# A change to a kernel

A Trainium2 kernel in Tile for eight cores. Each change is traced through the code before it is run; then its result is given, and at the end why.

## The inputs

From the reference program:

~~~python
kernel_name = 'mk_xattn_seq_d1_seqx_r4_04629a'
~~~

The reference program's inputs, by name, type and shape, before any split over the cores:

~~~text
x: bfloat16 [4, 1024, 256]
ctx_1024: bfloat16 [4, 77, 256]
L0_xattn_sa_ln_g: bfloat16 [256]
L0_xattn_sa_ln_b: bfloat16 [256]
L0_xattn_sa_in_w: bfloat16 [768, 256]
L0_xattn_sa_in_b: bfloat16 [768]
L0_xattn_sa_out_w: bfloat16 [256, 256]
L0_xattn_sa_out_b: bfloat16 [256]
L0_xattn_ca_q_ln_g: bfloat16 [256]
L0_xattn_ca_q_ln_b: bfloat16 [256]
L0_xattn_ca_kv_ln_g: bfloat16 [256]
L0_xattn_ca_kv_ln_b: bfloat16 [256]
L0_xattn_ca_in_w: bfloat16 [768, 256]
L0_xattn_ca_in_b: bfloat16 [768]
L0_xattn_ca_out_w: bfloat16 [256, 256]
L0_xattn_ca_out_b: bfloat16 [256]
L0_xattn_moe_ln_g: bfloat16 [256]
L0_xattn_moe_ln_b: bfloat16 [256]
L0_xattn_router_w: bfloat16 [8, 256]
L0_xattn_router_b: bfloat16 [8]
L0_xattn_e_fc1_w: bfloat16 [8, 1024, 256]
L0_xattn_e_fc1_b: bfloat16 [8, 1024]
L0_xattn_e_fc2_w: bfloat16 [8, 256, 1024]
L0_xattn_e_fc2_b: bfloat16 [8, 256]
~~~

## The kernel

This version passes the check below.

~~~python
import concourse.bass as bass
import concourse.tile as tile
from concourse import mybir
from concourse.masks import make_identity
BF = mybir.dt.bfloat16
F32 = mybir.dt.float32
U32 = mybir.dt.uint32
ACT = mybir.ActivationFunctionType
ALU = mybir.AluOpType
AX = mybir.AxisListType
P = 128
D = 256
S = 1024
OWN = 512
H = 16
NE = 8
FF = 1024
KC = 77
PRE = "L0_xattn_"
def input_shard_spec():
    b = ("core_a", "core_b")
    return {"x": (b, None, None), "ctx_1024": (b, None, None)}
def kernel(tc, ins, outs):
    nc = tc.nc
    w = {k[len(PRE):]: v for k, v in ins.items() if k.startswith(PRE)}
    with (
        tc.sbuf_pool(name="const", bufs=1) as cp,
        tc.sbuf_pool(name="work", bufs=2) as wp,
        tc.psum_pool(name="psum", bufs=1) as pp,
    ):
        Kernel(nc, tc, ins, w, outs[0], cp, wp, pp).run()
class SaUnit:
    def __init__(self, k, t, hq, kc):
        self.k, self.t, self.hq, self.kc = k, t, hq, kc
    def scores(self):
        k, kc = self.k, self.kc
        self.sc = k.big()
        for b in range(2):
            k.nc.tensor.matmul(self.sc[:, b, :].rearrange("p (h q) -> p h q", h=4), k.kT[:, self.hq, kc * P:(kc + 1) * P],
                               k.qM[:, self.hq, 4 * b:4 * b + 4, self.t * P:(self.t + 1) * P], start=True, stop=True)
    def exp(self):
        self.ex = self.k.wp.tile([P, 2, 512], BF, name="ex", tag="ex", bufs=4)
        self.k.nc.scalar.activation(self.ex[:], self.sc[:], ACT.Exp, scale=0.25)
    def av(self):
        k, kc, hq = self.k, self.kc, self.hq
        e = self.ex[:].rearrange("p a b -> p (a b)")
        if kc == 0:
            k.sa_acc = k.acc((P, 8, 32))
            k.nc.tensor.matmul(k.sa_acc[:].rearrange("p a b -> p (a b)"), k.zero[0:1, 0:P], k.zero[0:1, 0:256], start=True, stop=False)
        for h in range(8):
            k.nc.tensor.matmul(k.sa_acc[:, h, 0:17], e[:, h * P:(h + 1) * P], k.V[:, kc, hq * 8 + h, :], start=False, stop=kc == 7 and h == 7)
        if kc == 7:
            k.normalize(0, self.t, hq, k.sa_acc, k.a_tok)
            if hq == 1:
                k.side.append(k.chain(self.t))
class CaUnit:
    def __init__(self, k, t, hq, q2T):
        self.k, self.t, self.hq, self.q2T, self.done = k, t, hq, q2T, False
    def scores(self):
        k = self.k
        self.sc = k.big()
        f = self.sc[:].rearrange("p a b -> p (a b)")
        for h in range(8):
            k.nc.tensor.matmul(f[:KC, h * P:(h + 1) * P], k.k2M[:, self.hq, h, :], self.q2T[:, self.hq, :], start=True, stop=True)
    def exp(self):
        self.ex = self.k.wp.tile([P, 2, 512], BF, name="ex", tag="ex", bufs=4)
        self.k.nc.scalar.activation(self.ex[:KC], self.sc[:KC], ACT.Exp, scale=0.25)
    def av(self):
        k = self.k
        acc = k.misc((P, 8, 32))
        e = self.ex[:].rearrange("p a b -> p (a b)")
        for h in range(8):
            k.nc.tensor.matmul(acc[:, h, 0:17], e[:KC, h * P:(h + 1) * P], k.V2[:KC, self.hq * 8 + h, :], start=True, stop=True)
        k.normalize(1, self.t, self.hq, acc, k.a2_tok)
        self.done = True
class Kernel:
    def __init__(self, nc, tc, ins, w, out, cp, wp, pp):
        self.nc, self.tc, self.ins, self.w, self.out = nc, tc, ins, w, out
        self.cp, self.wp, self.pp = cp, wp, pp
        self.halves = pp.tile([P, 2, 256], F32, name="halves")
        self.turn = 0
    def big(self, shape=(P, 2, 512), dt=F32):
        return self.pp.tile(list(shape), dt, name="big", tag="big", bufs=3)
    def acc(self, shape=(P, 512), dt=F32):
        return self.pp.tile(list(shape), dt, name="acc", tag="acc", bufs=1)
    def misc(self, shape=(P, 256), dt=F32):
        self.turn = 1 - self.turn
        a = self.halves[:, self.turn, :]
        n = 1
        for d in shape[1:]:
            n *= d
        if dt != F32:
            a = a.bitcast(dt)
        a = a[0:shape[0], 0:n]
        if len(shape) == 3:
            a = a.rearrange("p (a b) -> p a b", a=shape[1])
        return a
    def const(self, shape, dt, name):
        return self.cp.tile(list(shape), dt, name=name)
    def run(self):
        self.load()
        E = mybir.EngineType
        with self.tc.manual_schedule(engines={E.PE, E.Activation, E.DVE, E.Pool}):
            self.start()
            self.attention()
            self.moe()
            self.gather()
    def load(self):
        nc, w = self.nc, self.w
        const = self.const
        x, ctx = self.ins["x"], self.ins["ctx_1024"]
        self.xs = const([P, 8, D], BF, "xs")
        self.vecE = const([3, D], BF, "vecE")
        self.vecL = const([7, D], BF, "vecL")
        self.wT = {nm: const([P, 2, 3 * D], BF, f"{nm}_wT") for nm in ("sa", "ca")}
        self.woT = {nm: const([P, 2, D], BF, f"{nm}_woT") for nm in ("sa", "ca")}
        self.bc = {}
        for nm in ("sa", "ca"):
            self.bc[nm, "v"] = const([P, D], BF, f"{nm}_vb")
            self.bc[nm, "o"] = const([P, D], BF, f"{nm}_ob")
        self.rb = const([P, NE], BF, "rb")
        self.rw = const([NE, D], BF, "rw")
        self.b1 = const([64, P], BF, "b1")
        self.b2 = const([NE, D], BF, "b2")
        self.cx = const([P, D], BF, "cx")
        self.w1T = const([P, NE, 2, FF], BF, "w1T")
        self.w2T = const([P, NE, 8, D], BF, "w2T")
        for i, k in enumerate(("sa_ln_g", "sa_ln_b")):
            nc.scalar.dma_start(out=self.vecE[i:i + 1, :], in_=w[k][:].unsqueeze(0))
        nc.scalar.dma_start(out=self.vecE[2:3, :], in_=w["sa_in_b"][0:256].unsqueeze(0))
        nc.scalar.preload_act_table_set("natural_log_exp_and_others")
        dma = nc.sync.dma_start
        for hf in range(2):
            dma(out=self.xs[:, hf * 4:(hf + 1) * 4, :], in_=x[0, hf * 512:(hf + 1) * 512, :].rearrange("(t p) d -> p t d", p=P))
        nc.sync.dma_start_transpose(self.wT["sa"][:], w["sa_in_w"][:, :])
        dma(out=self.bc["sa", "v"][:], in_=w["sa_in_b"][512:768].partition_broadcast(P))
        dma(out=self.cx[:KC, :], in_=ctx[0, :, :])
        for i, k in enumerate(("ca_q_ln_g", "ca_q_ln_b", "ca_kv_ln_g", "ca_kv_ln_b", "moe_ln_g", "moe_ln_b")):
            dma(out=self.vecL[i:i + 1, :], in_=w[k][:].unsqueeze(0))
        dma(out=self.vecL[6:7, :], in_=w["ca_in_b"][0:256].unsqueeze(0))
        nc.sync.dma_start_transpose(self.wT["ca"][:], w["ca_in_w"][:, :])
        dma(out=self.bc["ca", "v"][:], in_=w["ca_in_b"][512:768].partition_broadcast(P))
        dma(out=self.bc["sa", "o"][:], in_=w["sa_out_b"][:].partition_broadcast(P))
        dma(out=self.bc["ca", "o"][:], in_=w["ca_out_b"][:].partition_broadcast(P))
        nc.sync.dma_start_transpose(self.woT["sa"][:], w["sa_out_w"][:, :])
        nc.sync.dma_start_transpose(self.woT["ca"][:], w["ca_out_w"][:, :])
        dma(out=self.rb[:], in_=w["router_b"][:].partition_broadcast(P))
        dma(out=self.rw[:], in_=w["router_w"][:, :])
        dma(out=self.b1[:], in_=w["e_fc1_b"][:, :].rearrange("e (c p) -> (e c) p", p=P))
        dma(out=self.b2[:], in_=w["e_fc2_b"][:, :])
        for e in range(NE):
            nc.sync.dma_start_transpose(self.w1T[:, e], w["e_fc1_w"][e, :, :])
            nc.sync.dma_start_transpose(self.w2T[:, e], w["e_fc2_w"][e, :, :])
    def start(self):
        nc, const = self.nc, self.const
        pid = nc.partition_id()
        self.half = half = pid % 2
        self.ident = const([P, P], BF, "ident")
        make_identity(nc, self.ident[:])
        self.eps = const([P, 1], F32, "eps")
        nc.gpsimd.memset(self.eps[:], 1e-5)
        self.mask = const([P, 8], F32, "mask")
        nc.gpsimd.memset(self.mask[:], 1.0)
        nc.gpsimd.affine_select(out=self.mask[:], in_=self.mask[:], pattern=[[-16, 8]], compare_op=ALU.is_ge, fill=0.0, base=0, channel_multiplier=1)
        nc.gpsimd.affine_select(out=self.mask[:], in_=self.mask[:], pattern=[[16, 8]], compare_op=ALU.is_ge, fill=0.0, base=15, channel_multiplier=-1)
        self.V = const([P, 8, H, 17], BF, "V")
        nc.gpsimd.memset(self.V[:, :, :, 16:17], 1.0)
        self.V2 = const([P, H, 17], BF, "V2")
        nc.gpsimd.memset(self.V2[:, :, 16:17], 1.0)
        self.zero = const([P, 512], BF, "zero")
        nc.vector.memset(self.zero[:], 0.0)
        xh = const([P, 8, D], BF, "xh")
        nst = const([P, 8, 2], F32, "nst")
        mv = const([P, 8, 2], F32, "mv0")
        rs = const([P, 8], F32, "rs0")
        junk = const([P, D], F32, "junk")
        hT = self.hT = const([P, 2, S], BF, "hT")
        lnE = self.lnE = const([P, 2, 3], F32, "lnE")
        self.kT = const([P, 2, S], BF, "kT")
        self.qc = const([P, 2, OWN], BF, "qc")
        self.qM = const([P, 2, 8, OWN], BF, "qM")
        warm = self.big()
        for i in range(10):
            nc.tensor.matmul(warm[:, i % 2, :], self.zero[:, 0:P], self.zero[:], start=True, stop=True)
        def act_stats(t):
            nc.scalar.activation(junk[:], self.xs[:, t, :], ACT.Identity, scale=-1.0 / D, accum_out=nst[:, t, 0:1])
            nc.scalar.activation(junk[:], self.xs[:, t, :], ACT.Square, bias=nst[:, t, 0:1], accum_out=nst[:, t, 1:2])
        def xhat(t):
            if t < 6:
                nc.vector.tensor_scalar(xh[:, t, :], self.xs[:, t, :], mv[:, t, 0:1], rs[:, t:t + 1], ALU.subtract, ALU.mult)
            else:
                nc.vector.tensor_scalar(xh[:, t, :], self.xs[:, t, :], nst[:, t, 0:1], rs[:, t:t + 1], ALU.add, ALU.mult)
        def tr_half(hf):
            ps = self.big((P, 2, 512), BF)
            for t in range(4):
                for dc in range(2):
                    nc.tensor.transpose(ps[:, dc, t * P:(t + 1) * P], xh[:, hf * 4 + t, dc * P:(dc + 1) * P], self.ident[:])
            return ps
        def evac_half(hf, ps):
            dst = hT[:, :, hf * 512:(hf + 1) * 512]
            nc.vector.tensor_scalar(dst[:, 0], ps[:, 0, :], lnE[:, 0, 0:1], lnE[:, 0, 1:2], ALU.mult, ALU.add)
            nc.scalar.activation(dst[:, 1], ps[:, 1, :], ACT.Identity, scale=lnE[:, 1, 0:1], bias=lnE[:, 1, 1:2])
        act_stats(6)
        self.stats_many([self.xs[:, t, :] for t in range(4)], [mv[:, t, :] for t in range(4)])
        self.rstd(rs[:, 0:4], mv[:, 0:4, 1])
        act_stats(7)
        ps = self.misc((P, 2, 4), BF)
        for dc in range(2):
            nc.tensor.transpose(ps[:, dc, 0:3], self.vecE[:, dc * P:(dc + 1) * P], self.ident[:3, :3])
        self.stats_many([self.xs[:, t, :] for t in (4, 5)], [mv[:, t, :] for t in (4, 5)])
        self.rstd(rs[:, 4:6], mv[:, 4:6, 1])
        self.rstd(rs[:, 6:8], nst[:, 6:8, 1], scale=1.0 / D)
        for t in range(4):
            xhat(t)
        nc.vector.tensor_copy(lnE[:], ps[:, :, 0:3])
        p0 = tr_half(0)
        xhat(4)
        xhat(5)
        evac_half(0, p0)
        xhat(6)
        xhat(7)
        p1 = tr_half(1)
        evac_half(1, p1)
        k0 = self.k_mm(0, 0, self.big())
        self.q_proj(0, 0, 256)
        k1 = self.k_mm(0, 1, self.big())
        nc.scalar.activation(self.kT[:, 0, 0:512], k0[:, 0, :], ACT.Copy)
        self.q_mask(0, 0, 256, range(0, 6))
        for h in range(6, 8):
            nc.scalar.activation(self.qM[:, 0, h, 0:256], self.qc[:, 0, 0:256], ACT.Copy, scale=self.mask[:, h:h + 1])
        nc.vector.tensor_copy(self.kT[:, 0, 512:1024], k1[:, 0, :])
        self.xbo = const([P, 4, D], F32, "xbo")
        for t in range(4):
            nc.gpsimd.tensor_tensor(self.xbo[:, t, :], self.xs[:, bass.ds(half * 4 + t, 1), :].rearrange("p a d -> p (a d)"), self.bc["sa", "o"][:], ALU.add)
    def stats_many(self, xs, mvs):
        sts = []
        for xa in xs:
            st = self.wp.tile([P, 6], F32, name="st", tag="st", bufs=8)
            self.nc.vector.bn_stats(st[:], xa)
            sts.append(st)
        for st, mv in zip(sts, mvs):
            self.nc.vector.bn_aggr(mv, st[:])
    def stats(self, xa, mv, p=P):
        st = self.wp.tile([P, 6], F32, name="st", tag="st", bufs=8)
        self.nc.vector.bn_stats(st[:p], xa)
        self.nc.vector.bn_aggr(mv, st[:p])
    def rstd(self, r, var, scale=1.0, p=P):
        self.nc.scalar.activation(r, var, ACT.Ln, bias=self.eps[:p, 0:1], scale=scale)
        self.nc.scalar.activation(r, r, ACT.Exp, scale=-0.5)
    def k_mm(self, g, hf, ps):
        for dc in range(2):
            self.nc.tensor.matmul(ps[:, 0, :], self.wT["sa"][:, dc, D + g * P:D + (g + 1) * P], self.hT[:, dc, hf * 512:(hf + 1) * 512], start=dc == 0, stop=dc == 1)
        return ps
    def k_proj(self, g, c0):
        ps = self.misc()
        for dc in range(2):
            self.nc.tensor.matmul(ps[:], self.wT["sa"][:, dc, D + g * P:D + (g + 1) * P], self.hT[:, dc, c0:c0 + 256], start=dc == 0, stop=dc == 1)
        self.nc.vector.tensor_copy(self.kT[:, g, c0:c0 + 256], ps[:])
    def q_proj(self, g, c0, n):
        nc = self.nc
        ps = self.misc()
        for dc in range(2):
            nc.tensor.matmul(ps[:, :n], self.wT["sa"][:, dc, g * P:(g + 1) * P], self.hT[:, dc, bass.ds(self.half * OWN + c0, n)], start=dc == 0, stop=dc == 1)
        nc.vector.tensor_scalar(self.qc[:, g, c0:c0 + n], ps[:, :n], self.lnE[:, g, 2:3], None, ALU.add)
    def q_mask(self, g, c0, n, heads):
        for h in heads:
            self.nc.vector.tensor_scalar(self.qM[:, g, h, c0:c0 + n], self.qc[:, g, c0:c0 + n], self.mask[:, h:h + 1], None, ALU.mult)
    def v_proj(self, kt):
        nc = self.nc
        ps = self.misc()
        for dc in range(2):
            nc.tensor.matmul(ps[:, :D], self.hT[:, dc, kt * P:(kt + 1) * P], self.wT["sa"][:, dc, 2 * D:3 * D], start=dc == 0, stop=dc == 1)
        nc.vector.tensor_tensor(self.V[:, kt, :, 0:16], ps[:, :D].rearrange("p (h r) -> p h r", r=16),
                                self.bc["sa", "v"][:].rearrange("p (h r) -> p h r", r=16), ALU.add)
    def background(self):
        nc, const = self.nc, self.const
        for kt in range(2, 8):
            yield lambda: self.v_proj(kt)
        for c0 in range(0, S, 256):
            yield lambda: self.k_proj(1, c0)
        yield lambda: self.q_proj(1, 0, 256)
        yield lambda: self.q_mask(1, 0, 256, range(4))
        yield lambda: self.q_mask(1, 0, 256, range(4, 8))
        self.lnL = const([P, 2, 7], F32, "lnL")
        def vecs():
            ps = self.misc((P, 2, 8), BF)
            for dc in range(2):
                nc.tensor.transpose(ps[:, dc, 0:7], self.vecL[:, dc * P:(dc + 1) * P], self.ident[:7, :7])
            nc.vector.tensor_copy(self.lnL[:], ps[:, :, 0:7])
        yield vecs
        ch = const([P, D], BF, "ch")
        cT = const([P, 2, KC], BF, "cT")
        cmv = const([P, 2], F32, "cmv")
        crs = const([P, 1], F32, "crs")
        yield lambda: self.stats(self.cx[:KC, :], cmv[:KC, :], KC)
        def ctx_x():
            self.rstd(crs[:KC], cmv[:KC, 1:2], p=KC)
            nc.vector.tensor_scalar(ch[:KC, :], self.cx[:KC, :], cmv[:KC, 0:1], crs[:KC, 0:1], ALU.subtract, ALU.mult)
        yield ctx_x
        def ctx_t():
            ps = self.misc((P, 2, KC + 3), BF)
            for dc in range(2):
                nc.tensor.transpose(ps[:, dc, :KC], ch[:KC, dc * P:(dc + 1) * P], self.ident[:KC, :KC])
            for dc in range(2):
                nc.vector.tensor_scalar(cT[:, dc, :], ps[:, dc, :KC], self.lnL[:, dc, 2:3], self.lnL[:, dc, 3:4], ALU.mult, ALU.add)
        yield ctx_t
        kc2 = const([P, 2, KC], BF, "kc2")
        self.k2M = const([P, 2, 8, KC], BF, "k2M")
        def ctx_k():
            ps = self.misc((P, 2, 128))
            for g in range(2):
                for dc in range(2):
                    nc.tensor.matmul(ps[:, g, :KC], self.wT["ca"][:, dc, D + g * P:D + (g + 1) * P], cT[:, dc, :], start=dc == 0, stop=dc == 1)
            nc.vector.tensor_copy(kc2[:], ps[:, :, :KC])
        yield ctx_k
        def ctx_v():
            ps = self.misc()
            for dc in range(2):
                nc.tensor.matmul(ps[:KC, :D], cT[:, dc, :], self.wT["ca"][:, dc, 2 * D:3 * D], start=dc == 0, stop=dc == 1)
            nc.vector.tensor_tensor(self.V2[:KC, :, 0:16], ps[:KC, :D].rearrange("p (h r) -> p h r", r=16),
                                    self.bc["ca", "v"][:KC, :].rearrange("p (h r) -> p h r", r=16), ALU.add)
        yield ctx_v
        def k2mask(g):
            for h in range(8):
                nc.vector.tensor_scalar(self.k2M[:, g, h, :], kc2[:, g, :], self.mask[:, h:h + 1], None, ALU.mult)
        yield lambda: k2mask(0)
        yield lambda: k2mask(1)
        self.rwT = const([P, 2, NE], BF, "rwT")
        self.b1T = const([P, 64], F32, "b1T")
        def small():
            ps = self.misc((P, 128), BF)
            for dc in range(2):
                nc.tensor.transpose(ps[:, dc * NE:(dc + 1) * NE], self.rw[:, dc * P:(dc + 1) * P], self.ident[:NE, :NE])
            nc.tensor.transpose(ps[:, 64:128], self.b1[:, :], self.ident[:64, :64])
            nc.vector.tensor_copy(self.rwT[:], ps[:, 0:2 * NE].rearrange("p (c e) -> p c e", c=2))
            nc.vector.tensor_copy(self.b1T[:], ps[:, 64:128])
        yield small
        self.iota8 = const([P, NE], F32, "iota8")
        nc.gpsimd.iota(self.iota8[:], [[1, NE]], base=0, channel_multiplier=0, allow_small_or_imprecise_dtypes=True)
        yield lambda: self.q_proj(0, 256, 256)
        yield lambda: self.q_proj(1, 256, 256)
        for g in range(2):
            for hh in range(4):
                yield lambda: self.q_mask(g, 256, 256, range(2 * hh, 2 * hh + 2))
    def attention(self):
        nc, const = self.nc, self.const
        for nm, dt in (("x2", F32), ("x2o", F32), ("x3", F32), ("h3", BF)):
            setattr(self, nm, const([P, 4, D], dt, nm))
        self.h3T = const([P, 2, OWN], BF, "h3T")
        self.a_tok = const([P, 4, H, 16], BF, "a_tok")
        self.a2_tok = const([P, 4, H, 16], BF, "a2_tok")
        self.gate = const([P, 4, NE], F32, "gate")
        self.den = const([P, 2, 4, H], F32, "den")
        self.rcp = const([P, 2, 4, H], F32, "rcp")
        order = ((0, 0), (1, 0), (0, 1), (1, 1), (2, 0), (2, 1), (3, 0), (3, 1))
        self.stream = [SaUnit(self, t, hq, kc) for t, hq in order for kc in range(8)]
        self.stream.reverse()
        self.urgent = []
        self.side = [self.background()]
        self.fifo = []
        for i in range(3):
            self.issue()
            if i < 2:
                self.v_proj(i)
        while self.fifo or self.side:
            if self.fifo:
                u = self.fifo.pop(0)
                u.exp()
                self.issue()
                u.av()
            for g in list(self.side):
                step = next(g, None)
                if step is None:
                    self.side.remove(g)
                else:
                    step()
            if not self.fifo:
                self.issue()
    def issue(self):
        if self.urgent:
            u = self.urgent.pop(0)
        elif self.stream:
            u = self.stream.pop()
        else:
            return
        u.scores()
        self.fifo.append(u)
    def normalize(self, which, t, hq, acc, dst):
        nc = self.nc
        den = self.den[:, which, t, hq * 8:hq * 8 + 8]
        rcp = self.rcp[:, which, t, hq * 8:hq * 8 + 8]
        nc.vector.reciprocal(rcp, acc[:, :, 16])
        nc.vector.tensor_tensor(dst[:, t, hq * 8:hq * 8 + 8, :], acc[:, :, 0:16], rcp.unsqueeze(2).broadcast_to([P, 8, 16]), ALU.mult)
        nc.vector.tensor_copy(den, acc[:, :, 16])
    def chain(self, t):
        nc, wp = self.nc, self.wp
        st = {}
        q0 = t * P
        def tr(src):
            ps = self.misc((P, 2, P), BF)
            for dc in range(2):
                nc.tensor.transpose(ps[:, dc, :], src[:, dc * P:(dc + 1) * P], self.ident[:])
            st["ps"] = ps
        def tr_a(src):
            tr(src[:, t].rearrange("p h r -> p (h r)"))
            aT = wp.tile([P, 2, P], BF, name="aT", tag="aT", bufs=2)
            nc.vector.tensor_copy(aT[:], st["ps"][:])
            st["aT"] = aT
        def outp(nm, res, dst):
            ps = self.misc((P, D))
            for dc in range(2):
                nc.tensor.matmul(ps[:], st["aT"][:, dc, :], self.woT[nm][:, dc, :], start=dc == 0, stop=dc == 1)
            nc.vector.tensor_tensor(dst[:, t, :], ps[:], res[:, t, :], ALU.add)
            mv = wp.tile([P, 2], F32, name="mv", tag="mv", bufs=2)
            self.stats(dst[:, t, :], mv[:])
            st["mv"] = mv
        def xhat(src):
            r = wp.tile([P, 1], F32, name="rstd", tag="rstd", bufs=2)
            self.rstd(r[:], st["mv"][:, 1:2])
            xh = wp.tile([P, D], BF, name="xhc", tag="xhc", bufs=2)
            nc.vector.tensor_scalar(xh[:], src[:, t, :], st["mv"][:, 0:1], r[:], ALU.subtract, ALU.mult)
            st["xh"] = xh
        def tr_h(dst, i):
            tr(st["xh"])
            for dc in range(2):
                nc.vector.tensor_scalar(dst(dc), st["ps"][:, dc, :], self.lnL[:, dc, i:i + 1], self.lnL[:, dc, i + 1:i + 2], ALU.mult, ALU.add)
        yield lambda: tr_a(self.a_tok)
        yield lambda: outp("sa", self.xbo, self.x2)
        yield lambda: xhat(self.x2)
        nc.gpsimd.tensor_tensor(self.x2o[:, t, :], self.x2[:, t, :], self.bc["ca", "o"][:], ALU.add)
        h2T = wp.tile([P, 2, P], BF, name="h2T", tag="h2T", bufs=2)
        yield lambda: tr_h(lambda dc: h2T[:, dc, :], 0)
        q2T = wp.tile([P, 2, P], BF, name="q2T", tag="q2T", bufs=2)
        def q2p():
            ps = self.misc((P, 2, P))
            for g in range(2):
                for dc in range(2):
                    nc.tensor.matmul(ps[:, g, :], self.wT["ca"][:, dc, g * P:(g + 1) * P], h2T[:, dc, :], start=dc == 0, stop=dc == 1)
            for g in range(2):
                nc.vector.tensor_scalar(q2T[:, g, :], ps[:, g, :], self.lnL[:, g, 6:7], None, ALU.add)
        yield q2p
        us = [CaUnit(self, t, hq, q2T) for hq in range(2)]
        self.urgent += us
        while not us[1].done:
            yield lambda: None
        yield lambda: tr_a(self.a2_tok)
        yield lambda: outp("ca", self.x2o, self.x3)
        yield lambda: xhat(self.x3)
        yield lambda: tr_h(lambda dc: self.h3T[:, dc, q0:q0 + P], 4)
        lg = wp.tile([P, NE], F32, name="lg", tag="lg", bufs=2)
        mx = wp.tile([P, 8], F32, name="mx", tag="mx", bufs=2)
        ix = wp.tile([P, 8], U32, name="ix", tag="ix", bufs=2)
        ixf = wp.tile([P, 2], F32, name="ixf", tag="ixf", bufs=2)
        d = wp.tile([P, 4], F32, name="dd", tag="dd", bufs=2)
        g1 = wp.tile([P, NE], F32, name="g1", tag="g1", bufs=2)
        def logits():
            ps = self.misc()
            for dc in range(2):
                nc.tensor.matmul(ps[:, :NE], self.h3T[:, dc, t * P:(t + 1) * P], self.rwT[:, dc, :], start=dc == 0, stop=dc == 1)
            nc.vector.tensor_tensor(lg[:], ps[:, :NE], self.rb[:], ALU.add)
            nc.vector.max_with_indices(mx[:], ix[:], lg[:])
            nc.vector.tensor_tensor(d[:, 0:1], mx[:, 1:2], mx[:, 0:1], ALU.subtract)
            nc.vector.tensor_copy(ixf[:], ix[:, 0:2])
        yield logits
        def gates():
            nc.scalar.activation(d[:, 1:2], d[:, 0:1], ACT.Exp)
            nc.vector.tensor_scalar(d[:, 2:3], d[:, 1:2], 1.0, None, ALU.add)
            nc.vector.reciprocal(d[:, 2:3], d[:, 2:3])
            nc.vector.tensor_tensor(d[:, 3:4], d[:, 1:2], d[:, 2:3], ALU.mult)
            nc.vector.tensor_scalar(g1[:], self.iota8[:], ixf[:, 0:1], d[:, 2:3], ALU.is_equal, ALU.mult)
            nc.vector.tensor_scalar(self.gate[:, t, :], self.iota8[:], ixf[:, 1:2], d[:, 3:4], ALU.is_equal, ALU.mult)
            nc.vector.tensor_tensor(self.gate[:, t, :], self.gate[:, t, :], g1[:], ALU.add)
        yield gates
    def moe(self):
        nc, const, wp = self.nc, self.const, self.wp
        gT = const([NE, OWN], BF, "gT")
        gbf = const([P, 4, NE], BF, "gbf")
        nc.vector.tensor_copy(gbf[:], self.gate[:])
        ps = self.big((NE, OWN), BF)
        for t in range(4):
            nc.tensor.transpose(ps[:, t * P:(t + 1) * P], gbf[:, t, :], self.ident[:])
        nc.vector.tensor_copy(gT[:], ps[:])
        y = const([P, 4, D], F32, "y")
        for t in range(4):
            ps = self.misc()
            nc.tensor.matmul(ps[:, :D], gT[:, t * P:(t + 1) * P], self.b2[:, :], start=True, stop=True)
            nc.vector.tensor_tensor(y[:, t, :], ps[:, :D], self.x3[:, t, :], ALU.add)
        for e in range(NE):
            h1 = wp.tile([P, 8, OWN], BF, name="h1", tag="h1", bufs=2)
            for c2 in range(4):
                pb = self.big()
                for cc in range(2):
                    c = c2 * 2 + cc
                    for dc in range(2):
                        nc.tensor.matmul(pb[:, cc, :], self.w1T[:, e, dc, c * P:(c + 1) * P], self.h3T[:, dc, :], start=dc == 0, stop=dc == 1)
                    nc.scalar.activation(h1[:, c, :], pb[:, cc, :], ACT.Gelu, bias=self.b1T[:, e * 8 + c:e * 8 + c + 1])
            for t in range(4):
                ps = self.acc() if t % 2 else self.misc()
                for c in range(8):
                    nc.tensor.matmul(ps[:, :D], h1[:, c, t * P:(t + 1) * P], self.w2T[:, e, c, :], start=c == 0, stop=c == 7)
                nc.vector.scalar_tensor_tensor(y[:, t, :], ps[:, :D], self.gate[:, t, e:e + 1], y[:, t, :], ALU.mult, ALU.add)
        self.yb = const([P, 4, D], BF, "yb")
        for t in range(4):
            nc.vector.tensor_copy(self.yb[:, t, :], y[:, t, :])
    def gather(self):
        nc, tc = self.nc, self.tc
        every = self.const([P, 8, 1024], BF, "every")
        with tc.collective(replica_groups=[list(range(8))], shared_outs=[every[:]], sems=1) as cc:
            (recv,) = cc.sems
            inc = cc.remote_dma_broadcast_einops(every[:], self.yb[:].rearrange("p t d -> p (t d)"), remote_sem=recv, repeat="R p f -> S p R f")
            cc.wait_inc(recv, inc, acquire=[every[:]])
        for r in range(8):
            nc.sync.dma_start(out=self.out[r // 2, (r % 2) * 512:(r % 2 + 1) * 512, :].rearrange("(t p) d -> p t d", p=P),
                              in_=every[:, r, :].rearrange("p (t d) -> p t d", t=4))
~~~

## The check

Each version is built for the chip and then run in the instruction-level simulator with its race detector on. The run must end, and the outputs must be finite and agree with the reference within bounds. A version can fail by a data race, a semaphore race, a deadlock, NaN or inf, wrong values, a read of memory that it has not written, or a refusal by the build. The simulator fills memory that was never written with NaN and refuses most reads of bytes that still belong to an earlier tile. Tile gives a tile its slot at its first write; tiles of one tag take their slots in the order in which the code first writes them, while other ready work may be reordered; a deadlock over slots is found when the kernel is built.

## Change 1, to the kernel above

~~~diff
--- before.py
+++ after.py
@@ -262,9 +262,9 @@
         for dc in range(2):
             nc.tensor.matmul(ps[:, :n], self.wT["sa"][:, dc, g * P:(g + 1) * P], self.hT[:, dc, bass.ds(self.half * OWN + c0, n)], start=dc == 0, stop=dc == 1)
         nc.vector.tensor_scalar(self.qc[:, g, c0:c0 + n], ps[:, :n], self.lnE[:, g, 2:3], None, ALU.add)
-    def q_mask(self, g, c0, n, heads):
+    def q_mask(self, g, c0, n, heads, eng=None):
         for h in heads:
-            self.nc.vector.tensor_scalar(self.qM[:, g, h, c0:c0 + n], self.qc[:, g, c0:c0 + n], self.mask[:, h:h + 1], None, ALU.mult)
+            (eng or self.nc.vector).tensor_scalar(self.qM[:, g, h, c0:c0 + n], self.qc[:, g, c0:c0 + n], self.mask[:, h:h + 1], None, ALU.mult)
     def v_proj(self, kt):
         nc = self.nc
         ps = self.misc()
@@ -281,6 +281,9 @@
         yield lambda: self.q_proj(1, 0, 256)
         yield lambda: self.q_mask(1, 0, 256, range(4))
         yield lambda: self.q_mask(1, 0, 256, range(4, 8))
+        for g in range(2):
+            yield lambda: self.q_proj(g, 256, 256)
+            yield lambda: self.q_mask(g, 256, 256, range(8), nc.gpsimd)
         self.lnL = const([P, 2, 7], F32, "lnL")
         def vecs():
             ps = self.misc((P, 2, 8), BF)
@@ -293,6 +296,8 @@
         cmv = const([P, 2], F32, "cmv")
         crs = const([P, 1], F32, "crs")
         yield lambda: self.stats(self.cx[:KC, :], cmv[:KC, :], KC)
+        yield None
+        yield None
         def ctx_x():
             self.rstd(crs[:KC], cmv[:KC, 1:2], p=KC)
             nc.vector.tensor_scalar(ch[:KC, :], self.cx[:KC, :], cmv[:KC, 0:1], crs[:KC, 0:1], ALU.subtract, ALU.mult)
@@ -322,7 +327,7 @@
         yield ctx_v
         def k2mask(g):
             for h in range(8):
-                nc.vector.tensor_scalar(self.k2M[:, g, h, :], kc2[:, g, :], self.mask[:, h:h + 1], None, ALU.mult)
+                nc.gpsimd.tensor_scalar(self.k2M[:, g, h, :], kc2[:, g, :], self.mask[:, h:h + 1], None, ALU.mult)
         yield lambda: k2mask(0)
         yield lambda: k2mask(1)
         self.rwT = const([P, 2, NE], BF, "rwT")
@@ -337,11 +342,6 @@
         yield small
         self.iota8 = const([P, NE], F32, "iota8")
         nc.gpsimd.iota(self.iota8[:], [[1, NE]], base=0, channel_multiplier=0, allow_small_or_imprecise_dtypes=True)
-        yield lambda: self.q_proj(0, 256, 256)
-        yield lambda: self.q_proj(1, 256, 256)
-        for g in range(2):
-            for hh in range(4):
-                yield lambda: self.q_mask(g, 256, 256, range(2 * hh, 2 * hh + 2))
     def attention(self):
         nc, const = self.nc, self.const
         for nm, dt in (("x2", F32), ("x2o", F32), ("x3", F32), ("h3", BF)):
@@ -369,10 +369,10 @@
                 self.issue()
                 u.av()
             for g in list(self.side):
-                step = next(g, None)
-                if step is None:
+                step = next(g, self)
+                if step is self:
                     self.side.remove(g)
-                else:
+                elif step is not None:
                     step()
             if not self.fifo:
                 self.issue()
@@ -424,8 +424,11 @@
             tr(st["xh"])
             for dc in range(2):
                 nc.vector.tensor_scalar(dst(dc), st["ps"][:, dc, :], self.lnL[:, dc, i:i + 1], self.lnL[:, dc, i + 1:i + 2], ALU.mult, ALU.add)
+        yield None
         yield lambda: tr_a(self.a_tok)
         yield lambda: outp("sa", self.xbo, self.x2)
+        yield None
+        yield None
         yield lambda: xhat(self.x2)
         nc.gpsimd.tensor_tensor(self.x2o[:, t, :], self.x2[:, t, :], self.bc["ca", "o"][:], ALU.add)
         h2T = wp.tile([P, 2, P], BF, name="h2T", tag="h2T", bufs=2)
@@ -439,12 +442,16 @@
             for g in range(2):
                 nc.vector.tensor_scalar(q2T[:, g, :], ps[:, g, :], self.lnL[:, g, 6:7], None, ALU.add)
         yield q2p
+        yield None
         us = [CaUnit(self, t, hq, q2T) for hq in range(2)]
         self.urgent += us
         while not us[1].done:
-            yield lambda: None
+            yield None
+        yield None
         yield lambda: tr_a(self.a2_tok)
         yield lambda: outp("ca", self.x2o, self.x3)
+        yield None
+        yield None
         yield lambda: xhat(self.x3)
         yield lambda: tr_h(lambda dc: self.h3T[:, dc, q0:q0 + P], 4)
         lg = wp.tile([P, NE], F32, name="lg", tag="lg", bufs=2)
@@ -462,6 +469,8 @@
             nc.vector.tensor_tensor(d[:, 0:1], mx[:, 1:2], mx[:, 0:1], ALU.subtract)
             nc.vector.tensor_copy(ixf[:], ix[:, 0:2])
         yield logits
+        yield None
+        yield None
         def gates():
             nc.scalar.activation(d[:, 1:2], d[:, 0:1], ACT.Exp)
             nc.vector.tensor_scalar(d[:, 2:3], d[:, 1:2], 1.0, None, ALU.add)
~~~

### Trace

1. The diff, hunk by hunk.
- `q_mask` gains `eng`; it writes `qM`, reads `qc` and `mask`.
- `background`: `q_proj(g, 256, 256)` (PSUM `halves`, `qc`) and a GpSimd `q_mask` over 8 heads move up, ahead of `vecs`.
- Two `yield None` before `ctx_x`.
- `k2mask` moves to GpSimd: `k2M`, `kc2`, `mask`.
- The old tail `q_proj`/`q_mask` steps are removed.
- `attention`: the end marker becomes `self`; `None` is an idle step.
- `chain`: idle steps around `tr_a`, `outp`, `q2p`, `logits`; tags aT, mv, rstd, xhc, h2T, q2T, lg, mx, ix, ixf, dd, g1 (bufs=2), big, ex.

2. Timeline. The prologue issues units 0 to 2; iteration i pops entry i-1 of the fifo, runs `exp`, `issue`, `av`, then one step of every side generator. Stream units: 0-7 (t0,hq0), 8-15 (1,0), 16-23 (0,1), 24-31 (1,1), 32-39 (2,0), 40-47 (2,1), 48-55 (3,0), 56-63 (3,1). Until a `CaUnit` enters, iteration i issues unit i+2. New background steps, one per iteration: 1-6 `v_proj` 2..7, 7-10 `k_proj`, 11 `q_proj(1,0)`, 12-13 masks, 14 `q_proj(0,256)`, 15 mask g0, 16 `q_proj(1,256)`, 17 mask g1, 18 `vecs`, 19 `stats`, 20-21 idle, 22 `ctx_x`, 23 `ctx_t`, 24 `ctx_k`, 25 `ctx_v`, 26 `k2mask(0)`, 27 `k2mask(1)`, 28 `small`, 29 the `iota` and removal.

3. Does the lambda bind the right `g`? The driver calls `step()` straight after `next`, while the generator is paused inside the trip, so steps 14-15 see g=0 and 16-17 see g=1. The inner functions that loop over `g` own their `g`.

4. Are `qM` and `kT` written before their readers are traced? Unit 16 (hq1, columns 0:128) is issued in iteration 14; steps 7-13 are unchanged and precede it. `qM[:, g, :, 256:512]` is first read by unit 32, issued no earlier than iteration 30, well after steps 15 and 17. All 8 heads, both g, columns 256:512 are covered, as the removed lines covered them.

5. `chain(0)`: unit 23 runs `av` in iteration 24, `normalize` writes `a_tok`, and the chain is appended before `list(self.side)`. Steps: 24 idle, 25 `tr_a`, 26 `outp`, 27-28 idle, 29 `xhat`, 30 `x2o` and `tr_h`, 31 `q2p`, 32 idle, 33 `urgent += us`. `tr_h` and `q2p` read `lnL`, written at 18. Ca0 is issued at 34, Ca1 at 35; they read `k2M` (26, 27), and `av` at 37, 38 reads `V2` (25). `done` is seen in iteration 38, whose step is the idle after the `while`. Then 39 `tr_a`, 40 `outp`, 43 `xhat`, 44 `tr_h`, 45 `logits` (reads `rwT`, step 28), 48 `gates` (reads `iota8`, step 29). Every producer precedes its reader.

6. `chain(1)`: unit 31 was issued at 29 and runs `av` at 32, so the offset is 8: `tr_a` 33, `outp` 34, `xhat` 37, `tr_h` 38, `q2p` 39, urgent 41, Ca issue 42 and 43, `av` 45 and 46, `tr_a` 47, `outp` 48, `xhat` 51, `tr_h` 52, `logits` 53, `gates` 56. Stream issue with the gaps: units 32-35 at 30-33, 36-41 at 36-41, 42-47 at 44-49; unit 47 runs `av` at 52. `chain(2)` starts at 52: `tr_a` 53, `outp` 54, `xhat` 57, `tr_h` 58, `q2p` 59, urgent 61, Ca issue 62, 63, `av` 65, 66, `tr_a` 67, `outp` 68, `xhat` 71, `logits` 73, `gates` 76. Units 48-59 issue at 50-61, 60-63 at 64-67; unit 63 runs `av` at 70, and `chain(3)` starts there: `tr_a` 71, `outp` 72, `xhat` 75, `q2p` 77, urgent 79.

7. Can a two-slot tag need a third tile while two are live? The order on each engine is fixed by `manual_schedule`, so an overlap could be a slot deadlock. `mv` is the one tag whose life grows, from `outp` to `xhat`, three iterations: [26,29], [34,37], [40,43], [48,51], [54,57], [68,71], [72,75], [83,86]; never more than one live. `aT`: [25,26], [33,34], [39,40], [47,48], [53,54], [67,68], [71,72], [82,83]. `q2T`: [31,35], [39,43], [59,63], [77,80]. `h2T`, `rstd`, `xhc` span at most two iterations. `d`, `ixf`, `lg`, `mx`, `ix`, `g1`: [45,48], [53,56], [73,76], then chain 3 alone. Two slots suffice throughout.

8. `halves` through `misc`: can an idle step let another user overwrite a half still awaited? Each of `tr_a`, `outp`, `tr_h`, `q2p`, `logits`, `q_proj`, `CaUnit.av` writes its half and traces the VectorE read inside the same call; `st["ps"]` is consumed within `tr_a` and `tr_h`. Both halves are 1 KiB of one 2 KiB bank, and the Trainium skill, "PSUM — Partial Sum Buffer", says a first matmul clears the written-bits of the whole bank. No step yields between `start=dc == 0` and `stop=dc == 1`, so no group is open when another starts. `halves` is one tensor, and Tile serialises two engines on one bank of it. `sa_acc` stays open over eight units in its own bank under tag acc.

9. The tail. After `av` of unit 63 at 70 the fifo is empty; `while self.fifo or self.side` continues on `side`. At 79 the chain fills `urgent`, and `if not self.fifo: self.issue()` issues Ca0. At 80 Ca0 runs `exp`, `issue` takes Ca1, Ca0 runs `av`; at 81 Ca1 finishes, `done` is set and the chain proceeds to `gates`. The marker `self` is never yielded, so removal comes only at exhaustion. The `big` order is untouched: `exp` frees a tile before `issue` takes the next of three.

10. GpSimd legality. The Trainium skill, "GPSIMD Engine Reference", bars PSUM for this engine. `qM`, `qc`, `kc2`, `k2M` (bf16) and `mask` (fp32) all come from `self.const`, the SBUF pool. All span 128 partitions from partition 0, with dim 0 as the partition; `k2M[:, g, h, :]` starts at a multiple of 154 bytes, aligned to the 2-byte element. How the builder lowers a per-partition scalar on GpSimd is not printed.

11. GpSimd neighbours. The same page warns that consecutive Pool instructions are no barrier between cores. The mask ops read `qc` and `kc2`, written by VectorE, and `mask`, written by `affine_select` on the same partitions, so each core reads only its own rows; heads write disjoint slices. The VectorE-to-Pool and Pool-to-TensorE edges are read-after-write in trace order, for which Tile emits the semaphores. The removed block carried no explicit wait. Pool order is mask 15, 17, `k2mask` 26, 27, `iota` 29, `x2o` 30; each waits only on work traced earlier, so no cycle forms. Multiplying bf16 by 0.0 or 1.0 is exact.

12. Weighing. No read precedes its writer, no tag exceeds its slots, no PSUM group is cut. The riskiest new access is the GpSimd write of `k2M` at steps 26-27, read by Ca0's matmul at 34; it is closed by the trace order, write before read, for which Tile emits the semaphore, and `nc.vector.tensor_copy(kc2[:], ps[:, :, :KC])` places the source in SBUF at step 24. The forecast is a pass.

Verdict before the run: it passes the check (chance of passing: 88 in 100).

### Result

The version passed the check.

## Why change 1 passed

A near version read memory that it had not written, or went out of bounds:

~~~text
concourse.bass_interp.WorkerFailure: Worker process crashed during simulation: 1 (exit code 1), 2 (exit code 1), 3 (exit code 1), 4 (exit code 1), 5 (exit code 1), 6 (exit code 1), 7 (exit code 1), 8 (exit code 1)
Worker 1 raised RuntimeError: Attempt to read data for sbuf tensor qM_199 (id: 39) accessed memory that's partially uninitialized
(The other workers' errors are in this exception's `raised`, and on stderr.)
~~~

From that version to this one:

~~~diff
--- before.py
+++ after.py
@@ -282,4 +282,7 @@
         yield lambda: self.q_mask(1, 0, 256, range(4))
         yield lambda: self.q_mask(1, 0, 256, range(4, 8))
+        for g in range(2):
+            yield lambda: self.q_proj(g, 256, 256)
+            yield lambda: self.q_mask(g, 256, 256, range(8), nc.gpsimd)
         self.lnL = const([P, 2, 7], F32, "lnL")
         def vecs():
@@ -340,9 +343,4 @@
         self.iota8 = const([P, NE], F32, "iota8")
         nc.gpsimd.iota(self.iota8[:], [[1, NE]], base=0, channel_multiplier=0, allow_small_or_imprecise_dtypes=True)
-        yield lambda: self.q_proj(0, 256, 256)
-        yield lambda: self.q_proj(1, 256, 256)
-        for g in range(2):
-            for hh in range(4):
-                yield lambda: self.q_mask(g, 256, 256, range(2 * hh, 2 * hh + 2), nc.gpsimd)
     def attention(self):
         nc, const = self.nc, self.const
~~~

The point most exposed is the order of the `qM[:, g, :, 256:512]` writes against their first reader, the `SaUnit.scores` matmul of unit 32 (t=2, hq=0), which reads columns 256:384 of all 8 heads. The deciding rule comes from the code and the check: `attention` runs one `background` step per iteration, dependencies follow trace order, so a read traced before its writer waits for nothing and meets unwritten bytes. The idle steps in `chain` delay the `CaUnit`s to iterations 34 and 35, so unit 32 is issued at iteration 30. The moved lines `for g in range(2): yield lambda: self.q_proj(g, 256, 256)` and its `q_mask` run at steps 14 to 17, ahead of that.

The near version left these steps at the tail. The diff shows no other difference, so `small` is step 24, the projections 25 and 26, and the g=0 masks 27 to 30. In iteration 30 `self.issue()` precedes the side step, so heads 6 and 7 are still unwritten. That fits "qM_199 ... partially uninitialized"; the message names no reader, but by this count unit 32 is the only unit issued before its `qM` slice is complete: unit 33 follows step 30, and unit 40, the first reader of these columns for g=1, follows the g=1 masks at 31 to 34.

In the original kernel the g=0 masks ended at 28 and the `CaUnit`s took iterations 30 and 31, pushing unit 32 to 32. Behaviour on a chip: not run.

The trace in hindsight. The forecast was right. Step 4 decided it: the `qM` columns 256:512 are written at steps 15 and 17, and unit 32 is issued at iteration 30, the pair that broke the near version. Step 12 ranked the `k2M` write as riskiest; the near run points to `qM` instead. Step 7 is false where it calls `mv` the one tag whose life grows: the idle steps also stretch `d` and `ixf` from `logits` to `gates` by two iterations and `q2T` by one. It also overstates `lg`, `mx` and `ix`, which live only inside `logits`, and `g1`, which lives only inside `gates`. Its conclusion that two slots suffice stands, and the other steps hold on recount. Step 10 left open how a per-partition scalar is lowered on GpSimd; the pass settles that for the build and the simulator, not for the chip. Step 7 rested on `manual_schedule` fixing the order, which is not printed; the build found no slot deadlock.

To carry over. When idle steps are added to generators that a driver advances once per iteration, recount the iteration at which each stream unit is issued and compare it with the step that writes its operands. Delaying the units that used to cut into the stream brings later readers forward.
